# Layer-0 feature sums taken for two blocks at a time, staged in a spent weight buffer and copied to `feat0` at the end

A Trainium2 kernel in raw Bass, reviewed for correctness before it was run.

## The reference

~~~python
import numpy as np
import jax
import jax.numpy as jnp
def _softmax(x, axis=-1):
    return jax.nn.softmax(x, axis=axis)
def _gelu(x):
    return jax.nn.gelu(x, approximate=True)
def _silu(x):
    return jax.nn.silu(x)
def _sigmoid(x):
    return jax.nn.sigmoid(x)
def _layernorm(x, axis=-1, eps=1e-05):
    m = jnp.mean(x, axis=axis, keepdims=True)
    v = jnp.var(x, axis=axis, keepdims=True)
    return (x - m) / jnp.sqrt(v + eps)
def _scatter_add(tgt, idx, src, axis=0):
    return tgt.at[idx].add(src)
def _segment_sum(src, seg, n):
    return jax.ops.segment_sum(src, seg, n)
kernel_name = 'mk_dlrm_tower_d1_rec_r8_5099cc'
def setup_inputs(seed: int=0):
    np.random.seed(seed)
    _w = jnp.asarray
    def _rec_inputs():
        import jax
        import jax.numpy as jnp
        _tk = jax.random.key(seed)
        dense_ctx = jax.random.normal(jax.random.fold_in(_tk, 190), (1024, 16), jnp.float32)
        ids = jnp.stack([jax.random.randint(jax.random.fold_in(_tk, 200 + f), (1024,), 0, v, jnp.int32) for f, v in enumerate([125000, 125000, 125000, 1250, 1000, 1000, 12500, 12500, 1000, 12500, 1000, 1250, 12500, 1250, 1000, 1250, 1000, 12500, 12500, 12500, 12500, 1250, 1000, 1000, 1250, 1000, 1250, 1000, 1250, 1250, 1000, 1000])], axis=1)
        tbl_0 = 0.05 * jax.random.normal(jax.random.fold_in(_tk, 500 + 0), (125000, 64), jnp.float32)
        tbl_1 = 0.05 * jax.random.normal(jax.random.fold_in(_tk, 500 + 1), (125000, 64), jnp.float32)
        tbl_2 = 0.05 * jax.random.normal(jax.random.fold_in(_tk, 500 + 2), (125000, 64), jnp.float32)
        tbl_3 = 0.05 * jax.random.normal(jax.random.fold_in(_tk, 500 + 3), (1250, 64), jnp.float32)
        tbl_4 = 0.05 * jax.random.normal(jax.random.fold_in(_tk, 500 + 4), (1000, 64), jnp.float32)
        tbl_5 = 0.05 * jax.random.normal(jax.random.fold_in(_tk, 500 + 5), (1000, 64), jnp.float32)
        tbl_6 = 0.05 * jax.random.normal(jax.random.fold_in(_tk, 500 + 6), (12500, 64), jnp.float32)
        tbl_7 = 0.05 * jax.random.normal(jax.random.fold_in(_tk, 500 + 7), (12500, 64), jnp.float32)
        tbl_8 = 0.05 * jax.random.normal(jax.random.fold_in(_tk, 500 + 8), (1000, 64), jnp.float32)
        tbl_9 = 0.05 * jax.random.normal(jax.random.fold_in(_tk, 500 + 9), (12500, 64), jnp.float32)
        tbl_10 = 0.05 * jax.random.normal(jax.random.fold_in(_tk, 500 + 10), (1000, 64), jnp.float32)
        tbl_11 = 0.05 * jax.random.normal(jax.random.fold_in(_tk, 500 + 11), (1250, 64), jnp.float32)
        tbl_12 = 0.05 * jax.random.normal(jax.random.fold_in(_tk, 500 + 12), (12500, 64), jnp.float32)
        tbl_13 = 0.05 * jax.random.normal(jax.random.fold_in(_tk, 500 + 13), (1250, 64), jnp.float32)
        tbl_14 = 0.05 * jax.random.normal(jax.random.fold_in(_tk, 500 + 14), (1000, 64), jnp.float32)
        tbl_15 = 0.05 * jax.random.normal(jax.random.fold_in(_tk, 500 + 15), (1250, 64), jnp.float32)
        tbl_16 = 0.05 * jax.random.normal(jax.random.fold_in(_tk, 500 + 16), (1000, 64), jnp.float32)
        tbl_17 = 0.05 * jax.random.normal(jax.random.fold_in(_tk, 500 + 17), (12500, 64), jnp.float32)
        tbl_18 = 0.05 * jax.random.normal(jax.random.fold_in(_tk, 500 + 18), (12500, 64), jnp.float32)
        tbl_19 = 0.05 * jax.random.normal(jax.random.fold_in(_tk, 500 + 19), (12500, 64), jnp.float32)
        tbl_20 = 0.05 * jax.random.normal(jax.random.fold_in(_tk, 500 + 20), (12500, 64), jnp.float32)
        tbl_21 = 0.05 * jax.random.normal(jax.random.fold_in(_tk, 500 + 21), (1250, 64), jnp.float32)
        tbl_22 = 0.05 * jax.random.normal(jax.random.fold_in(_tk, 500 + 22), (1000, 64), jnp.float32)
        tbl_23 = 0.05 * jax.random.normal(jax.random.fold_in(_tk, 500 + 23), (1000, 64), jnp.float32)
        tbl_24 = 0.05 * jax.random.normal(jax.random.fold_in(_tk, 500 + 24), (1250, 64), jnp.float32)
        tbl_25 = 0.05 * jax.random.normal(jax.random.fold_in(_tk, 500 + 25), (1000, 64), jnp.float32)
        tbl_26 = 0.05 * jax.random.normal(jax.random.fold_in(_tk, 500 + 26), (1250, 64), jnp.float32)
        tbl_27 = 0.05 * jax.random.normal(jax.random.fold_in(_tk, 500 + 27), (1000, 64), jnp.float32)
        tbl_28 = 0.05 * jax.random.normal(jax.random.fold_in(_tk, 500 + 28), (1250, 64), jnp.float32)
        tbl_29 = 0.05 * jax.random.normal(jax.random.fold_in(_tk, 500 + 29), (1250, 64), jnp.float32)
        tbl_30 = 0.05 * jax.random.normal(jax.random.fold_in(_tk, 500 + 30), (1000, 64), jnp.float32)
        tbl_31 = 0.05 * jax.random.normal(jax.random.fold_in(_tk, 500 + 31), (1000, 64), jnp.float32)
        _rk = jax.random.fold_in(_tk, 7)
        W_top1 = 0.0693375 * jax.random.normal(jax.random.fold_in(_tk, 801), (208, 512), jnp.float32)
        W_top2 = 0.0441942 * jax.random.normal(jax.random.fold_in(_tk, 802), (512, 256), jnp.float32)
        W_top3 = 0.0625 * jax.random.normal(jax.random.fold_in(_tk, 803), (256, 1), jnp.float32)
        b_top1 = jnp.zeros((512,), jnp.float32)
        b_top2 = jnp.zeros((256,), jnp.float32)
        return (dense_ctx, ids, tbl_0, tbl_1, tbl_2, tbl_3, tbl_4, tbl_5, tbl_6, tbl_7, tbl_8, tbl_9, tbl_10, tbl_11, tbl_12, tbl_13, tbl_14, tbl_15, tbl_16, tbl_17, tbl_18, tbl_19, tbl_20, tbl_21, tbl_22, tbl_23, tbl_24, tbl_25, tbl_26, tbl_27, tbl_28, tbl_29, tbl_30, tbl_31, W_top1, b_top1, W_top2, b_top2, W_top3)
    dense_ctx, ids, tbl_0, tbl_1, tbl_2, tbl_3, tbl_4, tbl_5, tbl_6, tbl_7, tbl_8, tbl_9, tbl_10, tbl_11, tbl_12, tbl_13, tbl_14, tbl_15, tbl_16, tbl_17, tbl_18, tbl_19, tbl_20, tbl_21, tbl_22, tbl_23, tbl_24, tbl_25, tbl_26, tbl_27, tbl_28, tbl_29, tbl_30, tbl_31, W_top1, b_top1, W_top2, b_top2, W_top3 = _rec_inputs()
    def _L0_rec_setup():
        import jax, jax.numpy as jnp
        import numpy as np
        B, F_SIZE, DIM = (256, 32, 64)
        LAYER_SIZES = (128, 128)
        def _cin_forward(inputs, Ws, bs):
            batch, _, dim = inputs.shape
            x0 = inputs
            h = inputs
            finals = []
            n_layers = len(Ws)
            for i in range(n_layers):
                H = h.shape[1]
                M = x0.shape[1]
                z = jnp.einsum('bhd,bmd->bhmd', h, x0).reshape(batch, H * M, dim)
                out = jnp.einsum('bcd,oc->bod', z, Ws[i]) + bs[i][None, :, None]
                out = jax.nn.relu(out)
                size = Ws[i].shape[0]
                if i != n_layers - 1:
                    h = out[:, :size // 2, :]
                    finals.append(out[:, size // 2:, :])
                else:
                    finals.append(out)
            result = jnp.concatenate(finals, axis=1)
            return jnp.sum(result, axis=-1)
        key = jax.random.key(seed)
        k1, k2, k3 = jax.random.split(key, 3)
        inputs = jax.random.normal(k1, (B, F_SIZE, DIM), dtype=jnp.float32)
        W0 = jax.random.normal(k2, (128, F_SIZE * F_SIZE), dtype=jnp.float32) * 0.03
        b0 = jnp.zeros((128,), dtype=jnp.float32)
        W1 = jax.random.normal(k3, (128, 64 * F_SIZE), dtype=jnp.float32) * 0.03
        b1 = jnp.zeros((128,), dtype=jnp.float32)
        return {'inputs': inputs, 'W0': W0, 'b0': b0, 'W1': W1, 'b1': b1}
    _L0_rec_all = _L0_rec_setup()
    _L0_rec_in = {k: v for k, v in _L0_rec_all.items() if k in ('W0', 'b0', 'W1', 'b1')}
    del _L0_rec_all
    return {'dense_ctx': dense_ctx, 'ids': ids, 'tbl_0': tbl_0, 'tbl_1': tbl_1, 'tbl_2': tbl_2, 'tbl_3': tbl_3, 'tbl_4': tbl_4, 'tbl_5': tbl_5, 'tbl_6': tbl_6, 'tbl_7': tbl_7, 'tbl_8': tbl_8, 'tbl_9': tbl_9, 'tbl_10': tbl_10, 'tbl_11': tbl_11, 'tbl_12': tbl_12, 'tbl_13': tbl_13, 'tbl_14': tbl_14, 'tbl_15': tbl_15, 'tbl_16': tbl_16, 'tbl_17': tbl_17, 'tbl_18': tbl_18, 'tbl_19': tbl_19, 'tbl_20': tbl_20, 'tbl_21': tbl_21, 'tbl_22': tbl_22, 'tbl_23': tbl_23, 'tbl_24': tbl_24, 'tbl_25': tbl_25, 'tbl_26': tbl_26, 'tbl_27': tbl_27, 'tbl_28': tbl_28, 'tbl_29': tbl_29, 'tbl_30': tbl_30, 'tbl_31': tbl_31, 'W_top1': W_top1, 'b_top1': b_top1, 'W_top2': W_top2, 'b_top2': b_top2, 'W_top3': W_top3, 'L0_rec_W0': _L0_rec_in['W0'], 'L0_rec_b0': _L0_rec_in['b0'], 'L0_rec_W1': _L0_rec_in['W1'], 'L0_rec_b1': _L0_rec_in['b1']}
def reference(dense_ctx, ids, tbl_0, tbl_1, tbl_2, tbl_3, tbl_4, tbl_5, tbl_6, tbl_7, tbl_8, tbl_9, tbl_10, tbl_11, tbl_12, tbl_13, tbl_14, tbl_15, tbl_16, tbl_17, tbl_18, tbl_19, tbl_20, tbl_21, tbl_22, tbl_23, tbl_24, tbl_25, tbl_26, tbl_27, tbl_28, tbl_29, tbl_30, tbl_31, W_top1, b_top1, W_top2, b_top2, W_top3, L0_rec_W0, L0_rec_b0, L0_rec_W1, L0_rec_b1):
    import jax
    import jax.numpy as jnp
    def _L0_rec_ref(inputs, W0, b0, W1, b1):
        import jax, jax.numpy as jnp
        import numpy as np
        B, F_SIZE, DIM = (256, 32, 64)
        LAYER_SIZES = (128, 128)
        def _cin_forward(inputs, Ws, bs):
            batch, _, dim = inputs.shape
            x0 = inputs
            h = inputs
            finals = []
            n_layers = len(Ws)
            for i in range(n_layers):
                H = h.shape[1]
                M = x0.shape[1]
                z = jnp.einsum('bhd,bmd->bhmd', h, x0).reshape(batch, H * M, dim)
                out = jnp.einsum('bcd,oc->bod', z, Ws[i]) + bs[i][None, :, None]
                out = jax.nn.relu(out)
                size = Ws[i].shape[0]
                if i != n_layers - 1:
                    h = out[:, :size // 2, :]
                    finals.append(out[:, size // 2:, :])
                else:
                    finals.append(out)
            result = jnp.concatenate(finals, axis=1)
            return jnp.sum(result, axis=-1)
        return _cin_forward(inputs, (W0, W1), (b0, b1))
    e = jnp.stack([tbl_0[ids[:, 0]], tbl_1[ids[:, 1]], tbl_2[ids[:, 2]], tbl_3[ids[:, 3]], tbl_4[ids[:, 4]], tbl_5[ids[:, 5]], tbl_6[ids[:, 6]], tbl_7[ids[:, 7]], tbl_8[ids[:, 8]], tbl_9[ids[:, 9]], tbl_10[ids[:, 10]], tbl_11[ids[:, 11]], tbl_12[ids[:, 12]], tbl_13[ids[:, 13]], tbl_14[ids[:, 14]], tbl_15[ids[:, 15]], tbl_16[ids[:, 16]], tbl_17[ids[:, 17]], tbl_18[ids[:, 18]], tbl_19[ids[:, 19]], tbl_20[ids[:, 20]], tbl_21[ids[:, 21]], tbl_22[ids[:, 22]], tbl_23[ids[:, 23]], tbl_24[ids[:, 24]], tbl_25[ids[:, 25]], tbl_26[ids[:, 26]], tbl_27[ids[:, 27]], tbl_28[ids[:, 28]], tbl_29[ids[:, 29]], tbl_30[ids[:, 30]], tbl_31[ids[:, 31]]], axis=1)
    z = _L0_rec_ref(e, L0_rec_W0, L0_rec_b0, L0_rec_W1, L0_rec_b1)
    z = z.reshape(z.shape[0], -1)
    h = jnp.concatenate([z, dense_ctx], axis=1)
    h = jnp.maximum(h @ W_top1 + b_top1, 0.0)
    h = jnp.maximum(h @ W_top2 + b_top2, 0.0)
    y = h @ W_top3
    return y
_drawn_inputs = setup_inputs
def setup_inputs(seed=0):
    import zlib
    import numpy as np
    out = dict(_drawn_inputs(seed))
    spreads = {'b_top1': (0.0, 2.0),
     'b_top2': (0.0, 2.0),
     'L0_rec_b0': (0.0, 0.1),
     'L0_rec_b1': (0.0, 0.568)}
    factors = {'tbl_0': 8.0,
     'tbl_1': 8.0,
     'tbl_2': 8.0,
     'tbl_3': 8.0,
     'tbl_4': 8.0,
     'tbl_5': 8.0,
     'tbl_6': 8.0,
     'tbl_7': 8.0,
     'tbl_8': 8.0,
     'tbl_9': 8.0,
     'tbl_10': 8.0,
     'tbl_11': 8.0,
     'tbl_12': 8.0,
     'tbl_13': 8.0,
     'tbl_14': 8.0,
     'tbl_15': 8.0,
     'tbl_16': 8.0,
     'tbl_17': 8.0,
     'tbl_18': 8.0,
     'tbl_19': 8.0,
     'tbl_20': 8.0,
     'tbl_21': 8.0,
     'tbl_22': 8.0,
     'tbl_23': 8.0,
     'tbl_24': 8.0,
     'tbl_25': 8.0,
     'tbl_26': 8.0,
     'tbl_27': 8.0,
     'tbl_28': 8.0,
     'tbl_29': 8.0,
     'tbl_30': 8.0,
     'tbl_31': 8.0,
     'L0_rec_W0': 8.0,
     'L0_rec_W1': 7.693,
     'dense_ctx': 8.0}
    for name, (base, spread) in spreads.items():
        noise = np.random.default_rng([zlib.crc32(name.encode()), seed]).standard_normal(out[name].shape)
        drawn = base * np.exp(spread * noise) if base else spread * noise
        out[name] = jnp.asarray(drawn.astype(out[name].dtype))
    for name, factor in factors.items():
        out[name] = (out[name] * factor).astype(out[name].dtype)
    return out
~~~

## The kernel before

This version passed the check below.

~~~python
import numpy as np
import concourse.bass as bass
from concourse import mybir
from contextlib import ExitStack
F32 = mybir.dt.float32
I32 = mybir.dt.int32
ALU = mybir.AluOpType
ACT = mybir.ActivationFunctionType
AX = mybir.AxisListType
P = 128
BATCH, FIELDS, DIM, DENSE = 1024, 32, 64, 16
OUT = 128
HID = OUT // 2
QUADS = P // FIELDS
ROWS = 16
COLS = ROWS * DIM
BLOCKS = BATCH // ROWS
BANK = 512
HALVES = COLS // BANK
ROTS = FIELDS // QUADS
L0_FULL = ROTS // 2
LOW = ROTS // 2
LEFT = FIELDS // 2
HBLKS = HID // FIELDS
PAIR = 2
HALF = ROTS // PAIR
L0_STEPS = LOW // PAIR
L1_STEPS = HBLKS * HALF
HREP_OPS = P // HID + QUADS
STEPS = L0_STEPS + L1_STEPS
RING = 5
SPLIT = (0, 1, 2, 4, 5, 6)
POOL_SPLIT = (1, 2, 4, 5, 6)
DVE_SPLIT = 0
PARTS = 3
NS, NPS = len(SPLIT), len(POOL_SPLIT)
L1_ORDER = (0, 1, 2, 3, 7, 4, 5, 6)
F32R = mybir.dt.float32r
GROUP = 4
GROUPS = FIELDS // GROUP
AHEAD = 3
TILES = BATCH // P
TILE_BLOCKS = P // ROWS
assert GROUPS == TILE_BLOCKS and HBLKS == HALVES == PAIR
PITCH = BATCH * DIM + 1024
H1, H2 = 512, 256
C1, C2 = H1 // P, H2 // P
MN = BATCH // BANK
def l0_base(n):
    return L0_STEPS + (n - 1) * STEPS
def l1_base(n):
    return n * STEPS + 2 * L0_STEPS
def l1_used(n, k):
    return l1_base(n) + L1_ORDER.index(k) + 1
def is_past(n, m):
    return not isinstance(n, int) or n > m
def is_first(n):
    return not is_past(n, 0)
LAST = BLOCKS - 1
LAST_BASE = l1_base(LAST) - L0_STEPS
L1_SLOT = [l1_base(b) % RING for b in range(2)]
assert 2 * STEPS % RING == 0
def cin_mlp(nc, ids, dense_t, w0_first, w0_second, w0l_first, w0l_second, w1, b0, b1, w_top1, b_top1, w_top2, b_top2, w_top3,
            tables, y):
    ctx = ExitStack()
    with ctx:
        def sb(name, shape, dt=F32):
            return ctx.enter_context(nc.sbuf_tensor(name, shape, dt))
        def pb(name, shape):
            return ctx.enter_context(nc.psum_tensor(name, shape, F32))
        def sem(name):
            return ctx.enter_context(nc.semaphore(name))
        fields_dram = nc.dram_tensor("fields_dram", (2 * FIELDS, PITCH), F32).ap()
        idx_first = sb("idx_first", [P, FIELDS], I32)
        idx = [sb(f"idx{g}", [P, GROUP], I32) for g in range(GROUPS)]
        emb = sb("emb", [P, FIELDS, DIM])
        rot_low = [sb(f"rot_low{b}", [P, LOW, COLS]) for b in range(2)]
        rot_high = sb("rot_high", [P, ROTS - LOW, COLS])
        xrep = sb("xrep", [P, COLS])
        prod = [sb(f"prod{r}", [P, PAIR, COLS]) for r in range(RING)]
        relu = sb("relu", [P, 2, COLS])
        relu0, relu1 = relu[:, 0, :], relu[:, 1, :]
        zh = [sb(f"zh{u}", [P, PAIR, COLS], F32R) for u in range(PARTS)]
        zl = [sb(f"zl{u}", [P, PAIR, COLS], F32R) for u in range(PARTS)]
        left_x = sb("left_x", [P, BANK])
        left_y = sb("left_y", [P, BANK])
        left_z = sb("left_z", [P, BANK])
        left_parts = sb("left_parts", [P, BANK], F32R)
        w0_sb = sb("w0_sb", [P, LOW, OUT])
        w0b_sb = sb("w0b_sb", [P, LOW, OUT])
        w0l_sb = sb("w0l_sb", [P, HALVES, OUT])
        w0lb_sb = sb("w0lb_sb", [P, HALVES, OUT])
        w0l_parts = sb("w0l_parts", [P, HALVES, OUT], F32R)
        w1h = sb("w1h", [P, NS * PAIR, OUT], F32R)
        w1l = sb("w1l", [P, NS * PAIR, OUT], F32R)
        w1_sb = sb("w1_sb", [P, L1_STEPS * PAIR, OUT])
        b0_sb = sb("b0_sb", [P, 1])
        b1_sb = sb("b1_sb", [P, 1])
        wt1_sb = sb("wt1_sb", [P, 2, H1])
        bt1_sb = sb("bt1_sb", [P, C1])
        wt2_sb = sb("wt2_sb", [P, C1, H2])
        bt2_sb = sb("bt2_sb", [P, C2])
        wt3_sb = sb("wt3_sb", [P, C2])
        feat0 = sb("feat0", [P, BATCH])
        feat1 = sb("feat1", [P, BATCH])
        h1_sb = [prod[c // PAIR][:, c % PAIR, :] for c in range(C1)]
        h2_sb = relu
        y_sb = prod[C1 // PAIR][0:1, 0, :]
        out0 = pb("out0", [P, COLS])
        out1 = pb("out1", [P, COLS])
        hrep = pb("hrep", [P, HBLKS, COLS])
        banks = [hrep[:, j // HALVES, (j % HALVES) * BANK:(j % HALVES + 1) * BANK] for j in range(4)] + \
                [out0[:, j * BANK:(j + 1) * BANK] for j in range(2)] + \
                [out1[:, j * BANK:(j + 1) * BANK] for j in range(2)]
        idx_first_loaded = sem("idx_first_loaded")
        idx_loaded = [sem(f"idx_loaded{g}") for g in range(GROUPS)]
        group_started = sem("group_started")
        gathered = [sem(f"gathered{g}") for g in range(GROUPS)]
        scratch_written = [sem(f"scratch_written{g}") for g in range(GROUPS)]
        xrep_loaded = sem("xrep_loaded")
        left_loaded = sem("left_loaded")
        rot_low_loaded = [[sem(f"rot_low_loaded{b}_{t}") for t in range(L0_STEPS)] for b in range(2)]
        rot_high_loaded = [sem(f"rot_high_loaded{t}") for t in range(L0_STEPS, HALF)]
        w0_loaded = sem("w0_loaded")
        w1_loaded = sem("w1_loaded")
        bias_loaded = sem("bias_loaded")
        top_loaded = sem("top_loaded")
        w0_folded = sem("w0_folded")
        w0l_rounded = sem("w0l_rounded")
        w0l_split = sem("w0l_split")
        w1_rounded = sem("w1_rounded")
        w1_split = sem("w1_split")
        zeroed = sem("zeroed")
        prod_made = sem("prod_made")
        prod_used = sem("prod_used")
        split_rounded = sem("split_rounded")
        pool_split_made = sem("pool_split_made")
        dve_split_made = sem("dve_split_made")
        left_made = sem("left_made")
        left_rounded = sem("left_rounded")
        left_split = sem("left_split")
        left_used = sem("left_used")
        relu0_made = sem("relu0_made")
        relu1_made = sem("relu1_made")
        hrep_made = sem("hrep_made")
        sum0_made = sem("sum0_made")
        sum1_made = sem("sum1_made")
        h1_done = sem("h1_done")
        h1_made = sem("h1_made")
        h2_done = sem("h2_done")
        h2_made = sem("h2_made")
        y_done = sem("y_done")
        y_made = sem("y_made")
        y_stored = sem("y_stored")
        block = ctx.enter_context(nc.Block())
        def split_made(n, k):
            if k == DVE_SPLIT:
                return dve_split_made, n + 1
            return pool_split_made, n * NPS + (POOL_SPLIT.index(k) + 1)
        def over_tiles(eng, period, end):
            full = TILES - 2
            with eng.Fori(0, full) as i:
                for v in range(TILE_BLOCKS):
                    period(i * TILE_BLOCKS + v, v, i + (1 + (v + AHEAD) // GROUPS))
            start = full * TILE_BLOCKS
            tail = start + TILE_BLOCKS - 1
            for n in range(start, tail):
                v = n % TILE_BLOCKS
                period(n, v, TILES - 1 if v + AHEAD < GROUPS else None)
            pairs = (end - tail) // 2
            with eng.Fori(0, pairs) as i:
                for u in range(2):
                    period(i * 2 + (tail + u), TILE_BLOCKS - 1 + u, None)
            for n in range(tail + 2 * pairs, end):
                period(n, n % TILE_BLOCKS, None)
        @block.gpsimd
        def _(pool):
            def gather(f, src, c):
                pool.indirect_dma_start(
                    out=emb[:, f, :], out_offset=None, in_=tables[f],
                    in_offset=bass.IndirectOffsetOnAxis(ap=src[:, c:c + 1], axis=0),
                ).then_inc(gathered[f // GROUP], 16)
            def load_idx(g, tile):
                pool.dma_start(idx[g][:, :], ids[bass.ds(tile * P, P), g * GROUP:(g + 1) * GROUP]
                               ).then_inc(idx_loaded[g], 16)
            def gather_group(g, tile):
                pool.wait_ge(idx_loaded[g], tile * 16)
                pool.sem_inc(group_started, 1)
                for c in range(GROUP):
                    gather(g * GROUP + c, idx[g], c)
            def split(n, k, slot):
                u = SPLIT.index(k)
                pool.wait_ge(split_rounded, n * NS + (u + 1))
                pool.tensor_tensor(zl[u % PARTS][:, :, :], prod[(slot + k) % RING][:, :, :],
                                   zh[u % PARTS][:, :, :].bitcast(F32), ALU.subtract).then_inc(pool_split_made, 1)
            def period(n, v, tile):
                slot = L1_SLOT[v % 2]
                for k in POOL_SPLIT:
                    split(n, k, slot)
                if tile is not None:
                    g = (v + AHEAD) % GROUPS
                    gather_group(g, tile)
                    if not (isinstance(tile, int) and g == GROUPS - 1):
                        after, tile_after = (g + 1) % GROUPS, tile + (g + 1) // GROUPS
                        pool.wait_ge(scratch_written[after], tile_after * 32)
                        load_idx(after, tile_after)
            pool.wait_ge(idx_first_loaded, 16)
            for f in range(FIELDS):
                gather(f, idx_first, f)
            for g in range(AHEAD + 1):
                load_idx(g, 1)
            for g in range(AHEAD):
                pool.wait_ge(scratch_written[g], 32)
                gather_group(g, 1)
            pool.wait_ge(scratch_written[AHEAD], 32)
            over_tiles(pool, period, LAST)
            for k in POOL_SPLIT:
                split(LAST, k, LAST_BASE)
        @block.sync
        def _(sp):
            def write_scratch(t, g):
                sp.wait_ge(gathered[g], (t + 1) * (16 * GROUP))
                for c in range(2):
                    row = c * FIELDS + g * GROUP
                    sp.dma_start(
                        fields_dram[row:row + GROUP, bass.ds(t * (P * DIM), P * DIM)].rearrange(
                            "f (p d) -> p f d", d=DIM),
                        emb[:, g * GROUP:(g + 1) * GROUP, :]).then_inc(scratch_written[g], 16)
            def scratch_ready(n):
                for g in range(GROUPS):
                    sp.wait_ge(scratch_written[g], n * (32 // TILE_BLOCKS) + 32)
            def load_rotations(n, t, tile, loaded):
                for q in range(QUADS):
                    row = t * PAIR * QUADS + q
                    rows = fields_dram[row:row + FIELDS, bass.ds(n * COLS, COLS)]
                    both = bass.AP(tensor=rows.tensor, offset=rows.offset,
                                   ap=[[PITCH, FIELDS], [QUADS * PITCH, PAIR], [1, COLS]])
                    sp.dma_start(tile[q * FIELDS:(q + 1) * FIELDS, :, :], both).then_inc(loaded, 16)
            def load_l0(n, b, new_tile=False):
                cols = bass.ds(n * COLS, COLS)
                if new_tile:
                    scratch_ready(n)
                if not is_first(n):
                    sp.wait_ge(prod_made, l0_base(n - 1) + L0_STEPS if is_past(n, 1) else L0_STEPS)
                for q in range(QUADS):
                    sp.dma_start(xrep[q * FIELDS:(q + 1) * FIELDS, :], fields_dram[0:FIELDS, cols]
                                 ).then_inc(xrep_loaded, 16)
                for t in range(L0_STEPS):
                    if is_past(n, 1):
                        sp.wait_ge(prod_made, l1_base(n - 2) + (HALF + t + 1))
                    load_rotations(n, t, rot_low[b][:, t * PAIR:(t + 1) * PAIR, :], rot_low_loaded[b][t])
                if not is_first(n):
                    sp.wait_ge(left_made, n)
                for tile, row in ((left_x, 0), (left_y, LEFT)):
                    for q in range(QUADS):
                        sp.dma_start(tile[q * FIELDS:(q + 1) * FIELDS, :],
                                     fields_dram[row:row + LEFT, cols].rearrange("i (h c) -> h i c", h=HALVES)
                                     ).then_inc(left_loaded, 16)
            def load_high(n):
                for t in range(L0_STEPS, HALF):
                    if not is_first(n):
                        sp.wait_ge(prod_made, l1_base(n - 1) + (HALF + t + 1))
                    at = (t - L0_STEPS) * PAIR
                    load_rotations(n, t, rot_high[:, at:at + PAIR, :], rot_high_loaded[t - L0_STEPS])
            def period(n, v, tile):
                load_l0(n + 2, v % 2, new_tile=v == TILE_BLOCKS - 2)
                load_high(n + 1)
                if tile is not None:
                    write_scratch(tile, (v + AHEAD) % GROUPS)
            sp.dma_start(idx_first[:, :], ids[0:P, :]).then_inc(idx_first_loaded, 16)
            for g in range(GROUPS):
                write_scratch(0, g)
            for n in range(2):
                load_l0(n, n, new_tile=n == 0)
            load_high(0)
            for g in range(AHEAD):
                write_scratch(1, g)
            over_tiles(sp, period, LAST - 1)
            load_high(LAST)
            sp.wait_ge(y_made, MN)
            sp.dma_start(y.rearrange("b o -> o b"), y_sb[0:1, :]).then_inc(y_stored, 16)
            sp.wait_ge(y_stored, 16)
        @block.scalar
        def _(act):
            act.dma_start(w0_sb[:, :, :], w0_first).then_inc(w0_loaded, 16)
            act.dma_start(w0b_sb[:, :, :], w0_second).then_inc(w0_loaded, 16)
            act.dma_start(w0l_sb[:, :, :], w0l_first).then_inc(w0_loaded, 16)
            act.dma_start(w0lb_sb[:, :, :], w0l_second).then_inc(w0_loaded, 16)
            act.dma_start(b0_sb[:, :], b0).then_inc(bias_loaded, 16)
            act.dma_start(b1_sb[:, :], b1).then_inc(bias_loaded, 16)
            act.dma_start(w1_sb[:, :, :], w1).then_inc(w1_loaded, 16)
            act.wait_ge(zeroed, 1)
            act.dma_start(feat0[0:DENSE, :], dense_t).then_inc(top_loaded, 16)
            act.dma_start(wt1_sb[:, :, :], w_top1).then_inc(top_loaded, 16)
            act.dma_start(bt1_sb[:, :], b_top1).then_inc(top_loaded, 16)
            act.dma_start(wt2_sb[:, :, :], w_top2).then_inc(top_loaded, 16)
            act.dma_start(bt2_sb[:, :], b_top2).then_inc(top_loaded, 16)
            act.dma_start(wt3_sb[:, :], w_top3).then_inc(top_loaded, 16)
            def finish_l0(n):
                act.wait_ge(left_used, n + 1)
                if not is_first(n):
                    act.wait_ge(sum0_made, n)
                act.activation(relu0[HID:P, :], out0[HID:P, :], ACT.Relu,
                               bias=b0_sb[HID:P, :]).then_inc(relu0_made, 1)
            def replicate_h(n, j):
                if j == 0:
                    act.wait_ge(left_used, n + 1)
                if not is_first(n):
                    act.wait_ge(prod_made, l1_base(n - 1) + (j + 1) * HALF)
                rows = HID if j == 0 else FIELDS
                for c in range(P // rows):
                    to = slice(c * rows, (c + 1) * rows)
                    h = slice(0, HID) if j == 0 else slice((c + j) % HBLKS * FIELDS, ((c + j) % HBLKS + 1) * FIELDS)
                    act.activation(hrep[to, j, :], out0[h, :], ACT.Relu, bias=b0_sb[h, :]).then_inc(hrep_made, 1)
            def finish_l1(n, base=None):
                base = l1_base(n) if base is None else base
                act.wait_ge(prod_used, base + L1_STEPS)
                if not is_first(n):
                    act.wait_ge(sum1_made, n)
                act.activation(relu1[:, :], out1[:, :], ACT.Relu, bias=b1_sb[:, :]).then_inc(relu1_made, 1)
            def round_left(n):
                act.wait_ge(left_made, n + 1)
                if not is_first(n):
                    act.wait_ge(left_used, n)
                act.activation(left_parts[:, :], left_z[:, :], ACT.Copy).then_inc(left_rounded, 1)
            def round_split(n, k, slot, base=None):
                base = l1_base(n) if base is None else base
                u = SPLIT.index(k)
                act.wait_ge(prod_made, base + (k + 1))
                if u >= PARTS:
                    act.wait_ge(prod_used, base + (L1_ORDER.index(SPLIT[u - PARTS]) + 1))
                elif not is_first(n):
                    before = max(w for w in range(NS) if w % PARTS == u)
                    act.wait_ge(prod_used, l1_used(n - 1, SPLIT[before]))
                act.activation(zh[u % PARTS][:, :, :], prod[(slot + k) % RING][:, :, :],
                               ACT.Copy).then_inc(split_rounded, 1)
            def period(n, b):
                slot = L1_SLOT[b]
                round_left(n + 1)
                for u in range(2):
                    round_split(n, SPLIT[u], slot)
                if not is_first(n):
                    finish_l1(n - 1)
                round_split(n, SPLIT[2], slot)
                finish_l0(n + 1)
                replicate_h(n + 1, 0)
                for u in range(3, NS):
                    round_split(n, SPLIT[u], slot)
                replicate_h(n + 1, 1)
            act.wait_ge(w0_folded, 4)
            act.activation(w0l_parts[:, :, :], w0l_sb[:, :, :], ACT.Copy).then_inc(w0l_rounded, 1)
            act.wait_ge(w1_loaded, 16)
            for u in range(NS):
                act.activation(w1h[:, u * PAIR:(u + 1) * PAIR, :],
                               w1_sb[:, SPLIT[u] * PAIR:(SPLIT[u] + 1) * PAIR, :], ACT.Copy).then_inc(w1_rounded, 1)
            act.wait_ge(bias_loaded, 32)
            round_left(0)
            finish_l0(0)
            replicate_h(0, 0)
            replicate_h(0, 1)
            for n in range(3):
                period(n, n % 2)
            with act.Fori(1, BLOCKS // 2 - 1) as i:
                period(i * 2 + 1, 1)
                period(i * 2 + 2, 0)
            finish_l1(LAST - 1)
            for u in range(NS):
                round_split(LAST, SPLIT[u], LAST_BASE, LAST_BASE)
            finish_l1(LAST, LAST_BASE)
            act.wait_ge(top_loaded, 96)
            for j in range(C1 * MN):
                c, half = j // MN, j % MN
                act.wait_ge(h1_done, j + 1)
                act.activation(h1_sb[c][:, half * BANK:(half + 1) * BANK], banks[j], ACT.Relu,
                               bias=bt1_sb[:, c:c + 1]).then_inc(h1_made, 1)
            for j in range(C2 * MN):
                c, half = j // MN, j % MN
                act.wait_ge(h2_done, j + 1)
                act.activation(h2_sb[:, c, half * BANK:(half + 1) * BANK], banks[j], ACT.Relu,
                               bias=bt2_sb[:, c:c + 1]).then_inc(h2_made, 1)
            for half in range(MN):
                act.wait_ge(y_done, half + 1)
                act.activation(y_sb[0:1, half * BANK:(half + 1) * BANK], banks[C2 * MN + half][0:1, :],
                               ACT.Copy).then_inc(y_made, 1)
        @block.vector
        def _(dve):
            nc.vector.memset(feat0[:, :], 0.0).then_inc(zeroed, 1)
            dve.wait_ge(w0_loaded, 64)
            for rows, k in ((slice(FIELDS, HID), slice(0, 1)), (slice(HID, P), slice(0, 1)), (slice(0, P), slice(1, LOW))):
                nc.vector.tensor_tensor(w0_sb[rows, k, :], w0_sb[rows, k, :], w0b_sb[rows, k, :],
                                        ALU.add).then_inc(w0_folded, 1)
            nc.vector.tensor_tensor(w0l_sb[:, :, :], w0l_sb[:, :, :], w0lb_sb[:, :, :], ALU.add).then_inc(w0_folded, 1)
            dve.wait_ge(w0l_rounded, 1)
            for q in (1, 3):
                rows = slice(q * FIELDS, (q + 1) * FIELDS)
                nc.vector.tensor_tensor(w0l_parts[rows, :, :], w0l_sb[rows, :, :],
                                        w0l_parts[rows, :, :].bitcast(F32), ALU.subtract).then_inc(w0l_split, 1)
            for u in range(NS):
                dve.wait_ge(w1_rounded, u + 1)
                nc.vector.tensor_tensor(w1l[:, u * PAIR:(u + 1) * PAIR, :],
                                        w1_sb[:, SPLIT[u] * PAIR:(SPLIT[u] + 1) * PAIR, :],
                                        w1h[:, u * PAIR:(u + 1) * PAIR, :].bitcast(F32),
                                        ALU.subtract).then_inc(w1_split, 1)
            def twice(ap):
                return ap.unsqueeze(1).broadcast_to([P, PAIR, COLS])
            def product(slot, in0, in1):
                nc.vector.tensor_tensor(prod[slot % RING][:, :, :], in0, in1, ALU.mult).then_inc(prod_made, 1)
            def wait_l1_freed(n, k):
                if k in SPLIT:
                    dve.wait_ge(*split_made(n, k))
                else:
                    dve.wait_ge(prod_used, l1_used(n, k))
            def products_l0(n, b, slot, nth, before=None):
                dve.wait_ge(xrep_loaded, (n + 1) * (16 * QUADS))
                for t in range(L0_STEPS):
                    dve.wait_ge(rot_low_loaded[b][t], nth * (16 * QUADS))
                    if before is not None:
                        wait_l1_freed(before, L1_STEPS - RING + t)
                    product(slot + t, twice(xrep[:, :]), rot_low[b][:, t * PAIR:(t + 1) * PAIR, :])
                    if t == 0:
                        dve.wait_ge(left_loaded, (n + 1) * (2 * 16 * QUADS))
                        if not is_first(n):
                            dve.wait_ge(left_split, n)
                        nc.vector.tensor_tensor(left_z[:, :], left_x[:, :], left_y[:, :], ALU.mult).then_inc(left_made, 1)
                dve.wait_ge(left_rounded, n + 1)
                nc.vector.tensor_tensor(left_parts[HID:P, :], left_z[HID:P, :],
                                        left_parts[HID:P, :].bitcast(F32), ALU.subtract).then_inc(left_split, 1)
            def split(n, slot):
                u = SPLIT.index(DVE_SPLIT)
                dve.wait_ge(split_rounded, n * NS + (u + 1))
                nc.vector.tensor_tensor(zl[u % PARTS][:, :, :], prod[(slot + DVE_SPLIT) % RING][:, :, :],
                                        zh[u % PARTS][:, :, :].bitcast(F32), ALU.subtract).then_inc(dve_split_made, 1)
            def products_l1(n, b, slot, base, l0_steps=L0_STEPS):
                for k in range(L1_STEPS):
                    j, t = k // HALF, k % HALF
                    if t == 0:
                        dve.wait_ge(hrep_made, n * HREP_OPS + (HREP_OPS if j else HREP_OPS - QUADS))
                    if j == 0 and t >= L0_STEPS:
                        dve.wait_ge(rot_high_loaded[t - L0_STEPS], (n + 1) * (16 * QUADS))
                    if k >= RING:
                        if k - RING in SPLIT:
                            dve.wait_ge(*split_made(n, k - RING))
                        else:
                            dve.wait_ge(prod_used, base + (L1_ORDER.index(k - RING) + 1))
                    elif k >= RING - l0_steps:
                        dve.wait_ge(prod_used, base + (k - RING + 1))
                    elif is_first(n):
                        if base + (k - RING + 1) > 0:
                            dve.wait_ge(prod_used, base + (k - RING + 1))
                    else:
                        wait_l1_freed(n - 1, L1_STEPS - RING + l0_steps + k)
                    tiles, at = (rot_low[b], t) if t < L0_STEPS else (rot_high, t - L0_STEPS)
                    product(slot + k, twice(hrep[:, j, :]), tiles[:, at * PAIR:(at + 1) * PAIR, :])
                    if k == DVE_SPLIT + 2:
                        split(n, slot)
                    if k == 5 and not is_first(n):
                        sum_l1(n - 1)
            def sum_l0(n):
                dve.wait_ge(relu0_made, n + 1)
                nc.vector.tensor_reduce(feat0[HID:P, bass.ds(n * ROWS, ROWS)],
                                        relu0[HID:P, :].rearrange("p (r d) -> p r d", d=DIM),
                                        AX.X, ALU.add).then_inc(sum0_made, 1)
            def sum_l1(n):
                dve.wait_ge(relu1_made, n + 1)
                nc.vector.tensor_reduce(feat1[:, bass.ds(n * ROWS, ROWS)],
                                        relu1[:, :].rearrange("p (r d) -> p r d", d=DIM),
                                        AX.X, ALU.add).then_inc(sum1_made, 1)
            def period(n, b, nth_next):
                products_l0(n + 1, 1 - b, L1_SLOT[b] - L0_STEPS, nth_next, None if is_first(n) else n - 1)
                sum_l0(n)
                products_l1(n, b, L1_SLOT[b], l1_base(n))
            products_l0(0, 0, 0, 1)
            period(0, 0, 1)
            with dve.Fori(0, BLOCKS // 2 - 1) as i:
                period(i * 2 + 1, 1, i + 2)
                period(i * 2 + 2, 0, i + 2)
            sum_l0(LAST)
            products_l1(LAST, LAST % 2, LAST_BASE, LAST_BASE, 0)
            sum_l1(LAST)
        @block.tensor
        def _(pe):
            def step(slot, s, w, out, start, stop):
                pe.wait_ge(prod_made, s + 1)
                for j in range(PAIR):
                    for half in range(HALVES):
                        c = slice(half * BANK, (half + 1) * BANK)
                        mm = nc.tensor.matmul(out[:, c], w[:, j, :], prod[slot % RING][:, j, c],
                                              start=start and j == 0, stop=stop and j == PAIR - 1)
                mm.then_inc(prod_used, 1)
            def matmuls_l0(n, s, slot):
                if not is_first(n):
                    pe.wait_ge(relu0_made, n)
                    pe.wait_ge(hrep_made, n * HREP_OPS)
                for t in range(L0_STEPS):
                    step(slot + t, s + t, w0_sb[:, t * PAIR:(t + 1) * PAIR, :], out0, t == 0, False)
                pe.wait_ge(left_split, n + 1)
                for half in range(HALVES):
                    mm = nc.tensor.matmul(out0[:, half * BANK:(half + 1) * BANK], w0l_parts[:, half, :],
                                          left_parts[:, :], start=False, stop=True)
                mm.then_inc(left_used, 1)
            def matmuls_l1(n, s, slot):
                if not is_first(n):
                    pe.wait_ge(relu1_made, n)
                for at, k in enumerate(L1_ORDER):
                    start, stop = at == 0, at == L1_STEPS - 1
                    if k not in SPLIT:
                        step(slot + k, s + k, w1_sb[:, k * PAIR:(k + 1) * PAIR, :], out1, start, stop)
                        continue
                    u = SPLIT.index(k)
                    pe.wait_ge(*split_made(n, k))
                    for j in range(PAIR):
                        for part, (w, z) in enumerate(((w1h, zh[u % PARTS]), (w1l, zh[u % PARTS]), (w1h, zl[u % PARTS]))):
                            for half in range(HALVES):
                                c = slice(half * BANK, (half + 1) * BANK)
                                mm = nc.tensor.matmul(out1[:, c], w[:, u * PAIR + j, :], z[:, j, c],
                                                      start=start and j == 0 and part == 0,
                                                      stop=stop and j == PAIR - 1 and part == 2)
                    mm.then_inc(prod_used, 1)
            def period(n, b):
                matmuls_l0(n + 1, l0_base(n + 1), L1_SLOT[b] - L0_STEPS)
                matmuls_l1(n, l1_base(n), L1_SLOT[b])
            pe.wait_ge(w0_folded, 4)
            pe.wait_ge(w0l_split, 2)
            matmuls_l0(0, 0, 0)
            pe.wait_ge(w1_split, NS)
            period(0, 0)
            with pe.Fori(0, BLOCKS // 2 - 1) as i:
                period(i * 2 + 1, 1)
                period(i * 2 + 2, 0)
            matmuls_l1(LAST, LAST_BASE, LAST_BASE)
            pe.wait_ge(top_loaded, 96)
            pe.wait_ge(sum0_made, BLOCKS)
            pe.wait_ge(sum1_made, BLOCKS)
            for c in range(C1):
                for half in range(MN):
                    cols = slice(half * BANK, (half + 1) * BANK)
                    for k, feat in enumerate((feat0, feat1)):
                        mm = nc.tensor.matmul(banks[c * MN + half], wt1_sb[:, k, c * P:(c + 1) * P], feat[:, cols],
                                              start=k == 0, stop=k == 1)
                    mm.then_inc(h1_done, 1)
            pe.wait_ge(h1_made, C1 * MN)
            for c in range(C2):
                for half in range(MN):
                    cols = slice(half * BANK, (half + 1) * BANK)
                    for k in range(C1):
                        mm = nc.tensor.matmul(banks[c * MN + half], wt2_sb[:, k, c * P:(c + 1) * P],
                                              h1_sb[k][:, cols], start=k == 0, stop=k == C1 - 1)
                    mm.then_inc(h2_done, 1)
            pe.wait_ge(h2_made, C2 * MN)
            for half in range(MN):
                cols = slice(half * BANK, (half + 1) * BANK)
                for k in range(C2):
                    mm = nc.tensor.matmul(banks[C2 * MN + half][0:1, :], wt3_sb[:, k:k + 1], h2_sb[:, k, cols],
                                          start=k == 0, stop=k == C2 - 1)
                mm.then_inc(y_done, 1)
def lay_out(inputs):
    a = {name: np.asarray(v) for name, v in inputs.items()}
    i = np.arange(FIELDS)
    w0 = a["L0_rec_W0"].reshape(OUT, FIELDS, FIELDS)
    w1 = a["L0_rec_W1"].reshape(OUT, HID, FIELDS)
    first = np.stack([w0[:, i, (i + r) % FIELDS].T for r in range(LEFT + 1)])
    second = np.stack([w0[:, (i + r) % FIELDS, i].T for r in range(LEFT + 1)])
    w1r = np.stack([np.stack([w1[:, j * FIELDS + i, (i + r) % FIELDS].T for j in range(HBLKS)])
                    for r in range(FIELDS)])
    w1r = w1r.reshape(ROTS, QUADS, HBLKS, FIELDS, OUT)
    w1q = np.stack([np.stack([w1r[:, q, (q + j) % HBLKS] for j in range(HBLKS)])
                    for q in range(QUADS)])
    full = lambda w: w[:LEFT].reshape(LOW, P, OUT).transpose(1, 0, 2)
    def left(w):
        t = np.zeros((QUADS, HALVES, LEFT, HALVES, OUT), w.dtype)
        for half in range(HALVES):
            t[:, half, :, half, :] = w[LEFT, :LEFT]
        return t.reshape(P, HALVES, OUT)
    top1 = a["W_top1"]
    pad = np.zeros((HID - DENSE, H1), top1.dtype)
    tile0 = np.concatenate([top1[HID + OUT:], pad, top1[:HID]])
    return {
        "ids": a["ids"], "dense_t": a["dense_ctx"].T,
        "w0_first": full(first), "w0_second": full(second),
        "w0l_first": left(first), "w0l_second": left(second),
        "w1": w1q.transpose(0, 3, 1, 2, 4).reshape(P, L1_STEPS * PAIR, OUT),
        "b0": a["L0_rec_b0"].reshape(P, 1), "b1": a["L0_rec_b1"].reshape(P, 1),
        "w_top1": np.stack([tile0, top1[HID:HID + OUT]], axis=1),
        "b_top1": a["b_top1"].reshape(C1, P).T,
        "w_top2": a["W_top2"].reshape(C1, P, H2).transpose(1, 0, 2),
        "b_top2": a["b_top2"].reshape(C2, P).T,
        "w_top3": a["W_top3"].reshape(C2, P).T,
        **{f"tbl_{f}": a[f"tbl_{f}"] for f in range(FIELDS)},
    }
def kernel(**inputs):
    import concourse.bacc as bacc
    from concourse.bass_utils import run_bass_kernel_spmd
    nc = bacc.Bacc("TRN2", target_bir_lowering=False, num_devices=1)
    arrays, aps = {}, {}
    for name, a in lay_out(inputs).items():
        a = np.ascontiguousarray(a)
        arrays[f"in_{name}"] = a
        aps[name] = nc.dram_tensor(f"in_{name}", a.shape, mybir.dt.from_np(a.dtype), kind="ExternalInput").ap()
    y = nc.dram_tensor("out_y", (BATCH, 1), F32, kind="ExternalOutput").ap()
    tables = [aps.pop(f"tbl_{f}") for f in range(FIELDS)]
    cin_mlp(nc, tables=tables, y=y, **aps)
    r = run_bass_kernel_spmd(nc, [arrays], core_ids=[0])
    return r.results[0]["out_y"]
~~~

## The change

The layer-0 ReLU result of a block fills only 64 partitions, so its reduction on the Vector engine uses half the lanes. This version writes even blocks to the lower half of `relu0` and odd blocks to the upper half, and reduces both with one 128-partition `tensor_reduce` per pair. The sums collect in `sums0`, a flat view of `w0b_sb`, whose weights are no longer needed after the fold. Two strided ScalarE copies at the end put the sums into `feat0` in batch order.

~~~diff
--- before.py
+++ after.py
@@ -100,8 +100,9 @@
         bt1_sb = sb("bt1_sb", [P, C1])
         wt2_sb = sb("wt2_sb", [P, C1, H2])
         bt2_sb = sb("bt2_sb", [P, C2])
         wt3_sb = sb("wt3_sb", [P, C2])
+        sums0 = w0b_sb[:, :, :].rearrange("p k o -> p (k o)")
         feat0 = sb("feat0", [P, BATCH])
         feat1 = sb("feat1", [P, BATCH])
         h1_sb = [prod[c // PAIR][:, c % PAIR, :] for c in range(C1)]
         h2_sb = relu
@@ -144,8 +145,9 @@
         relu1_made = sem("relu1_made")
         hrep_made = sem("hrep_made")
         sum0_made = sem("sum0_made")
         sum1_made = sem("sum1_made")
+        feat0_made = sem("feat0_made")
         h1_done = sem("h1_done")
         h1_made = sem("h1_made")
         h2_done = sem("h2_done")
         h2_made = sem("h2_made")
@@ -295,13 +297,13 @@
             act.dma_start(bt1_sb[:, :], b_top1).then_inc(top_loaded, 16)
             act.dma_start(wt2_sb[:, :, :], w_top2).then_inc(top_loaded, 16)
             act.dma_start(bt2_sb[:, :], b_top2).then_inc(top_loaded, 16)
             act.dma_start(wt3_sb[:, :], w_top3).then_inc(top_loaded, 16)
-            def finish_l0(n):
+            def finish_l0(n, b, pair):
                 act.wait_ge(left_used, n + 1)
-                if not is_first(n):
-                    act.wait_ge(sum0_made, n)
-                act.activation(relu0[HID:P, :], out0[HID:P, :], ACT.Relu,
+                if b == 0 and not is_first(n):
+                    act.wait_ge(sum0_made, pair)
+                act.activation(relu0[b * HID:(b + 1) * HID, :], out0[HID:P, :], ACT.Relu,
                                bias=b0_sb[HID:P, :]).then_inc(relu0_made, 1)
             def replicate_h(n, j):
                 if j == 0:
                     act.wait_ge(left_used, n + 1)
@@ -333,17 +335,17 @@
                     before = max(w for w in range(NS) if w % PARTS == u)
                     act.wait_ge(prod_used, l1_used(n - 1, SPLIT[before]))
                 act.activation(zh[u % PARTS][:, :, :], prod[(slot + k) % RING][:, :, :],
                                ACT.Copy).then_inc(split_rounded, 1)
-            def period(n, b):
+            def period(n, b, pair_next):
                 slot = L1_SLOT[b]
                 round_left(n + 1)
                 for u in range(2):
                     round_split(n, SPLIT[u], slot)
                 if not is_first(n):
                     finish_l1(n - 1)
                 round_split(n, SPLIT[2], slot)
-                finish_l0(n + 1)
+                finish_l0(n + 1, 1 - b, pair_next)
                 replicate_h(n + 1, 0)
                 for u in range(3, NS):
                     round_split(n, SPLIT[u], slot)
                 replicate_h(n + 1, 1)
@@ -354,19 +356,24 @@
                 act.activation(w1h[:, u * PAIR:(u + 1) * PAIR, :],
                                w1_sb[:, SPLIT[u] * PAIR:(SPLIT[u] + 1) * PAIR, :], ACT.Copy).then_inc(w1_rounded, 1)
             act.wait_ge(bias_loaded, 32)
             round_left(0)
-            finish_l0(0)
+            finish_l0(0, 0, 0)
             replicate_h(0, 0)
             replicate_h(0, 1)
             for n in range(3):
-                period(n, n % 2)
+                period(n, n % 2, (n + 1) // 2)
             with act.Fori(1, BLOCKS // 2 - 1) as i:
-                period(i * 2 + 1, 1)
-                period(i * 2 + 2, 0)
+                period(i * 2 + 1, 1, i + 1)
+                period(i * 2 + 2, 0, i + 1)
             finish_l1(LAST - 1)
             for u in range(NS):
                 round_split(LAST, SPLIT[u], LAST_BASE, LAST_BASE)
+            act.wait_ge(sum0_made, BLOCKS // 2)
+            to = feat0[HID:P, :].rearrange("p (m b r) -> p b m r", b=2, r=ROWS)
+            for b in range(2):
+                act.activation(to[:, b], sums0[b * HID:(b + 1) * HID, :].rearrange("p (m r) -> p m r", r=ROWS),
+                               ACT.Copy).then_inc(feat0_made, 1)
             finish_l1(LAST, LAST_BASE)
             act.wait_ge(top_loaded, 96)
             for j in range(C1 * MN):
                 c, half = j // MN, j % MN
@@ -454,28 +461,29 @@
                     if k == DVE_SPLIT + 2:
                         split(n, slot)
                     if k == 5 and not is_first(n):
                         sum_l1(n - 1)
-            def sum_l0(n):
-                dve.wait_ge(relu0_made, n + 1)
-                nc.vector.tensor_reduce(feat0[HID:P, bass.ds(n * ROWS, ROWS)],
-                                        relu0[HID:P, :].rearrange("p (r d) -> p r d", d=DIM),
+            def sum_l0(pair):
+                dve.wait_ge(relu0_made, (pair + 1) * 2)
+                nc.vector.tensor_reduce(sums0[:, bass.ds(pair * ROWS, ROWS)],
+                                        relu0[:, :].rearrange("p (r d) -> p r d", d=DIM),
                                         AX.X, ALU.add).then_inc(sum0_made, 1)
             def sum_l1(n):
                 dve.wait_ge(relu1_made, n + 1)
                 nc.vector.tensor_reduce(feat1[:, bass.ds(n * ROWS, ROWS)],
                                         relu1[:, :].rearrange("p (r d) -> p r d", d=DIM),
                                         AX.X, ALU.add).then_inc(sum1_made, 1)
-            def period(n, b, nth_next):
+            def period(n, b, nth_next, pair=None):
                 products_l0(n + 1, 1 - b, L1_SLOT[b] - L0_STEPS, nth_next, None if is_first(n) else n - 1)
-                sum_l0(n)
+                if pair is not None:
+                    sum_l0(pair)
                 products_l1(n, b, L1_SLOT[b], l1_base(n))
             products_l0(0, 0, 0, 1)
             period(0, 0, 1)
             with dve.Fori(0, BLOCKS // 2 - 1) as i:
-                period(i * 2 + 1, 1, i + 2)
+                period(i * 2 + 1, 1, i + 2, i)
                 period(i * 2 + 2, 0, i + 2)
-            sum_l0(LAST)
+            sum_l0(LAST // 2)
             products_l1(LAST, LAST % 2, LAST_BASE, LAST_BASE, 0)
             sum_l1(LAST)
         @block.tensor
         def _(pe):
@@ -528,9 +536,9 @@
                 period(i * 2 + 1, 1)
                 period(i * 2 + 2, 0)
             matmuls_l1(LAST, LAST_BASE, LAST_BASE)
             pe.wait_ge(top_loaded, 96)
-            pe.wait_ge(sum0_made, BLOCKS)
+            pe.wait_ge(feat0_made, 2)
             pe.wait_ge(sum1_made, BLOCKS)
             for c in range(C1):
                 for half in range(MN):
                     cols = slice(half * BANK, (half + 1) * BANK)
~~~

## The check

The check is the build for the chip, then a run in the instruction-level simulator with its race detector on. The run must end, and the outputs must be finite and agree with the reference within bounds. The ways it can end:

A. it passes
B. a data race: two accesses to the same memory (SBUF, PSUM or DRAM) that nothing orders, a PSUM bank conflict among them
C. a semaphore race: a wait that different increments can meet, or an increment or clear that is not ordered with a wait and can change what the wait sees
D. deadlock or hang: instructions wait on each other for ever, whether the build finds the cycle, the simulator stops, or the run times out
E. NaN or inf turns up in an output or on the way
F. wrong values: finite, but they differ from the reference by more than the check allows
G. a read of memory that was never written or still holds another tile's data, or an access out of bounds
H. the build refuses the kernel: no space, an operand or instruction that the hardware rules do not allow, or a check of the builder such as low-precision accumulation
I. the chip stops the program with an error

## The review, before the run

Constants: BLOCKS = 64, so there are 32 pairs. ROWS = 16, COLS = 1024, LOW × OUT = 512.

**`sums0` over `w0b_sb`.** The view has 4 × 128 = 512 columns, and 32 pairs × 16 rows fill exactly 512. The last slice is 496..511, so nothing runs out of bounds.
- The DMA into `w0b_sb` is closed by `dve.wait_ge(w0_loaded, 64)`.
- Its only readers are the three DVE folds. DVE then passes `dve.wait_ge(w0l_rounded, 1)`, which ACT signals only after `act.wait_ge(w0_folded, 4)`. The folds are therefore complete before any sum is written.
- No other code reads `w0b_sb`.

**`relu0` halves, ACT writing and DVE reading.**
- `sum_l0(pair)` waits `relu0_made` ≥ 2·pair + 2, so both blocks are present. The first read covers no unwritten partition.
- For reuse, `finish_l0(2m, 0, m)` waits `sum0_made` ≥ m, so pairs 0..m−1 have been read.
- The odd block has no wait of its own. ACT passed the even block's wait earlier in its own stream, and that same reduction read the upper half too.
- Arguments by trip: the static periods n = 0, 1, 2 give (block 1, pair 0), (block 2, pair 1), (block 3, pair 1). In the loop, i = 1..30 gives block 2i+2 with pair i+1, and block 2i+3 with no wait. All of these match.

**Counts.**
- `relu0_made` still rises once per block to 64, so PE's `pe.wait_ge(relu0_made, n)` keeps its meaning and still protects `out0`.
- `sum0_made` gets 31 increments in the DVE loop (i = 0..30, in the odd periods) plus `sum_l0(LAST // 2)`. That is 32, and ACT waits for `BLOCKS // 2` = 32.
- `feat0_made` gets 2 and PE waits for 2. Each of these semaphores has one producing engine.

**Deadlock.**
- DVE's `sum_l0(m-1)` stands in period 2m−1, after `products_l0(2m)`, where the old odd-block sum stood, and it waits for the same `relu0_made` value.
- ACT's even-block wait is equivalent to the old one. The odd-block wait and the even-block sum were removed, so no new edge appears in the loops.
- At the tail, the last sum precedes `products_l1(LAST, ...)` on DVE. ACT copies before its final `finish_l1`, and PE asks for `feat0_made` only after `matmuls_l1(LAST, ...)`. No cycle forms.

**Ordering lost with the removed waits.**
- DVE no longer waits on `relu0_made` in even periods, but `products_l1` waits for `hrep_made`, which ACT raises after `finish_l0` of the same block.
- ACT's writes to `hrep`, `left_parts`, `zh` and `relu1` each have their own wait (`prod_made`, `left_used`, `prod_used`, `sum1_made`). None depended on `sum0_made`.

**`feat0`.**
- ACT waits for `zeroed` before the dense DMA, so its later copies follow the memset. PE gets the memset ordered through ACT and `top_loaded`.
- The layout is `"p (m b r) -> p b m r"`, so column 32m + 16b + r equals (2m+b)·16 + r. This is the old column of block 2m+b.
- Source and destination are both [64, 32, 16]. The two copies write interleaved but disjoint columns from one engine.

**PSUM and tail reuse.** The head's matmuls reuse `out0`, `out1` and `hrep`. ACT's `out0` reads precede `feat0_made`. DVE's `hrep` reads and ACT's `out1` reads precede the final `sum1_made`. `h2_sb` overwrites `relu` only after both sums.

**Operand rules.** `finish_l0` now reads partitions 64..127 and writes 0..63 for even blocks. `replicate_h` already shifts partitions on ACT, with the bias aligned to the input. Per the Trainium skill's VectorE page, the hang rule concerns two SBUF tensor inputs starting in different quadrants; the reduction has one input.

**Numerics.** The reduction axis and order are unchanged, and the extra copy is fp32 to fp32.

**Least trust.** The final copies deserve it: the short index `to[:, b]` on a four-dimensional view, and the two interleaved strided writes if the detector compared only bounding ranges. The existing scratch traffic already reads and writes interleaved column ranges of the same `fields_dram` rows and passed.

Chances: A 93%, B 2%, C 0.5%, D 1%, E 0.5%, F 1%, G 0.5%, H 1.3%, I 0.2%.

Forecast: A

## The result

The version passed the check.

## Why

The change holds because four things were renumbered together: the wait before the read, the reuse wait of `relu0`, the final count, and the columns of the sums, which the last copies put back into the unchanged order of `feat0`.

**Reuse of `relu0`.** Even blocks write the lower half and odd blocks the upper. Besides `left_used`, `finish_l0` waits on `sum0_made` only when `b == 0` and the block is not the first, with `act.wait_ge(sum0_made, pair)`. Block 2m passes m, so the reductions of pairs 0..m−1 have finished. One reduction reads both halves, so that wait also frees the upper half for block 2m+1, which ACT writes later in its own stream.

Keeping the old per-block argument would have hung. In code order, ACT has block 2's `finish_l0` before block 3's, and DVE has the reduction of pair 0 before that of pair 1. With `sum0_made` ≥ 2, block 2 would wait for pair 1's reduction. That reduction waits for `relu0_made` ≥ 4, which needs block 3.

**Both halves present before the read.** `dve.wait_ge(relu0_made, (pair + 1) * 2)` asks for both blocks. Inside the loop other waits nearly imply it. `products_l0(n + 1)` waits for `left_rounded`, and ACT's `round_left(n + 1)` follows its `finish_l0(n)`.

The last pair has no such cover. `sum_l0(LAST // 2)` follows `products_l1(62, ...)`, and the waits in that call reach back only to ACT work issued before `finish_l0(63)`. A wait of `pair + 1`, that is 32, would have been met long before, and the read of the upper half would have raced with block 63's write.

**Counts.** The DVE loop runs i = 0..30 and gives 31 increments of `sum0_made`; the sum after it makes 32. ACT waits for `BLOCKS // 2`, which is 32. PE was moved to `pe.wait_ge(feat0_made, 2)`. Left at `sum0_made` ≥ `BLOCKS`, it would have waited for 64 and never gone on.

**Storage.** `sums0` has `LOW * OUT` = 512 columns, and 32 pairs of 16 rows fill them exactly. The only readers of its weights are the DVE folds. Before any sum is written, DVE passes `dve.wait_ge(w0l_rounded, 1)`, and ACT raises that only after `act.wait_ge(w0_folded, 4)`. `w0_sb` has the same shape but could not have served, since PE reads it in every layer-0 step.

**Layout.** `"p (m b r) -> p b m r"` sends pair m, half b, row r to column 32m + 16b + r, which is (2m + b)·16 + r, the column the old code used for block 2m + b. With `(b m r)` the features would have met the wrong `dense_ctx` rows and the wrong `feat1` columns, and the output would have been finite and wrong.

**Tail.** ACT copies before its last `finish_l1`, and PE asks for `feat0_made` after its last layer-1 matmuls. The `relu` buffer is reused as `h2_sb` only after the last reductions have read it.

The broken variants above were not run. The pass does not show whether the change saves time, how close the values lie to the bound, or how the detector compares strided footprints.

## On a chip

Nothing shown is a run on a chip, so the gain from the wider reduction and the cost of the two strided ScalarE copies stay open. The Trainium skill's PSUM page says that two engines on one bank and quadrant at once raise an error and can return wrong data. By the code, the semaphores that guarded `out0` in the layer-0 steps before the change (`left_used`, `relu0_made`, `hrep_made`) still keep ACT and PE apart there.

## The review in hindsight

The forecast was right. The step that decided it was working out the reuse wait by trip: "The odd block has no wait of its own. ACT passed the even block's wait earlier in its own stream, and that same reduction read the upper half too." With the counts of 32 and the column formula 32m + 16b + r, that covered the reuse, the counts and the layout.

One argument was weaker than the rest. The worry about the two interleaved copies was eased by likening them to the `fields_dram` traffic, which is DMA on DRAM rather than one engine writing SBUF. The sounder ground was already in the review: the columns are disjoint.

The review also treated `(pair + 1) * 2` alike for all pairs. It could have added that the last pair is the one where no other wait stands in for it.

## What to carry to other kernels

When work that ran once per block is merged into once per pair, recount every wait on its semaphore: the reuse wait, the final wait, and any wait in another engine. An old per-block count can turn into a hang. Check separately the last trip outside the loop, where neighbouring waits may no longer cover a slip. When a spent buffer takes on a new job, find the last earlier access by each engine or DMA that uses it, and the wait that puts the new writer after that access has completed.
